# A change to a kernel

A Trainium2 kernel in raw Bass. Each change is traced through the code before it is run; then its result is given, and at the end why.

## The inputs

From the reference program:

~~~python
kernel_name = 'mk_cond_resid_d2_seqx_r2_36115d'
_drawn_inputs = setup_inputs
def setup_inputs(seed: int=0):
    np.random.seed(seed)
    _w = jnp.asarray
    def _rec_inputs():
        import jax
        import jax.numpy as jnp
        _rk = jax.random.key(seed)
        x = -7.109e-05 + 0.9999 * jax.random.normal(jax.random.fold_in(_rk, 1), (32, 128, 1024), jnp.float32)
        _lenS = 128 - jax.random.randint(jax.random.fold_in(_rk, 7), (32,), 0, max(1, 128 // 4) + 1, jnp.int32)
        _lenS2 = 128 - jax.random.randint(jax.random.fold_in(_rk, 8), (32,), 0, max(1, 128 // 4) + 1, jnp.int32)
        itok_B_1_198 = jax.random.randint(jax.random.fold_in(_rk, 11), (32,), 1, 199, jnp.int32)
        cond_1 = jax.random.uniform(jax.random.fold_in(_rk, 12), (32, 1), jnp.float32, 0.0, 1.37214)
        return (x, itok_B_1_198, cond_1)
    x, itok_B_1_198, cond_1 = _rec_inputs()
    def _L0_cond_setup():
        import jax, jax.numpy as jnp
        import numpy as np
        B, C, T = (128, 128, 1024)
        S, D = (200, 128)
        key = jax.random.key(seed)
        k1, k2, k3 = jax.random.split(key, 3)
        x = jax.random.normal(k1, (B, C, T), dtype=jnp.float32)
        conditions = jax.random.randint(k2, (B,), 0, S, dtype=jnp.int64)
        weights = jax.random.normal(k3, (S, C, D), dtype=jnp.float32) / jnp.sqrt(jnp.float32(C))
        return {'x': x, 'conditions': conditions, 'weights': weights}
    _L0_cond_all = _L0_cond_setup()
    _L0_cond_in = {k: v for k, v in _L0_cond_all.items() if k in ('weights',)}
    del _L0_cond_all
    def _L1_cond_setup():
        import jax, jax.numpy as jnp
        import numpy as np
        B, S, D_MODEL, NHEAD = (4, 1024, 1024, 16)
        HEAD_DIM = D_MODEL // NHEAD
        key = jax.random.key(seed)
        ks = jax.random.split(key, 6)
        scale = 1.0 / np.sqrt(D_MODEL)
        return {'hidden_states': jax.random.normal(ks[0], (B, S, D_MODEL), dtype=jnp.float32), 'attention_precision': jax.random.uniform(ks[1], (B, 1, 1), dtype=jnp.float32, minval=0.5, maxval=2.0), 'Wq': jax.random.normal(ks[2], (D_MODEL, D_MODEL), dtype=jnp.float32) * scale, 'Wk': jax.random.normal(ks[3], (D_MODEL, D_MODEL), dtype=jnp.float32) * scale, 'Wv': jax.random.normal(ks[4], (D_MODEL, D_MODEL), dtype=jnp.float32) * scale, 'Wo': jax.random.normal(ks[5], (D_MODEL, D_MODEL), dtype=jnp.float32) * scale}
    _L1_cond_all = _L1_cond_setup()
    _L1_cond_in = {k: v for k, v in _L1_cond_all.items() if k in ('Wq', 'Wk', 'Wv', 'Wo')}
    del _L1_cond_all
    return {'x': x, 'itok_B_1_198': itok_B_1_198, 'cond_1': cond_1, 'L0_cond_weights': _L0_cond_in['weights'], 'L1_cond_Wq': _L1_cond_in['Wq'], 'L1_cond_Wk': _L1_cond_in['Wk'], 'L1_cond_Wv': _L1_cond_in['Wv'], 'L1_cond_Wo': _L1_cond_in['Wo']}
def setup_inputs(seed=0):
    import zlib
    import numpy as np
    out = dict(_drawn_inputs(seed))
    spreads = {}
    factors = {}
    for name, (base, spread) in spreads.items():
        noise = np.random.default_rng([zlib.crc32(name.encode()), seed]).standard_normal(out[name].shape)
        drawn = base * np.exp(spread * noise) if base else spread * noise
        out[name] = jnp.asarray(drawn.astype(out[name].dtype))
    for name, factor in factors.items():
        out[name] = (out[name] * factor).astype(out[name].dtype)
    return out
~~~

## The kernel

This version passes the check below. Parts that the changes do not touch are left out, as marked.

~~~python
from contextlib import ExitStack
import numpy as np
import concourse.bass as bass
from concourse import mybir
B, S, D, H, HD = 32, 128, 1024, 16, 64
GB = 4
NG = B // GB
T = GB * S
DC = D // 128
NC = 4
NW = 200
NEG = -3.0e38
NGRP = 2 * NG
STEPS = 64
PAIR = 28
NP = B // 2
T_SEV = 64
T_ATT = T_SEV + PAIR * (NP - 2)
T_END = T_ATT + NGRP * STEPS
N_OUT = GB * 2
T_PAIR = T_END + N_OUT * DC
NPAIR = (NG - 1) * GB // 2
T_OUT = T_PAIR + NPAIR * PAIR
TICK = 4
T_START = -14
GROUP = (7, 0, 1, 2, 3, 4, 5, 6, 6, 7, 0, 1, 2, 3, 4, 5)
class At:
    def __init__(self):
        self.due = {}
    def put(self, t, item):
        self.due.setdefault(round(t * TICK), []).append(item)
    def __call__(self, tick):
        return self.due.get(tick, ())
def cond_attention(nc, x, idx, cond, w0, wq, wk, wv, wo, mask_d, ident_d, out):
    f32, f32r, i32 = mybir.dt.float32, mybir.dt.float32r, mybir.dt.int32
    ACT, ALU, AX = mybir.ActivationFunctionType, mybir.AluOpType, mybir.AxisListType.X
    pe, act, dve, pool, sp = nc.tensor, nc.scalar, nc.vector, nc.gpsimd, nc.sync
    x1_d = nc.dram_tensor("x1_scratch", [B, 128, D], f32).ap()
    xth_d = nc.dram_tensor("xth_scratch", [NG, 128, DC * T], f32).ap()
    xtl_d = nc.dram_tensor("xtl_scratch", [NG, 128, DC * T], f32).ap()
    v_d = nc.dram_tensor("v_scratch", [2, NG, 128, GB * 512], f32).ap()
    wh_d = nc.dram_tensor("wh_scratch", [4, 128, DC * 512], f32).ap()
    wl_d = nc.dram_tensor("wl_scratch", [4, 128, DC * 512], f32).ap()
    at_d = nc.dram_tensor("at_scratch", [NG, 128, DC * T], f32).ap()
    woh_d = nc.dram_tensor("woh_scratch", [8, 128, 4 * 512], f32).ap()
    wol_d = nc.dram_tensor("wol_scratch", [8, 128, 4 * 512], f32).ap()
    with ExitStack() as ctx:
        def sb(name, shape, dt=f32, where=ctx):
            return where.enter_context(nc.sbuf_tensor("t_" + name, shape, dt))
        def pb(name):
            return ctx.enter_context(nc.psum_tensor("p_" + name, [128, 512], f32))
        def sem(name):
            return ctx.enter_context(nc.semaphore(name))
# ... lines 54 to 59 left out
        XH = [sb("XH0", [128, DC, T], f32r)]
        XL = [sb("XL0", [128, DC, T], f32r)]
        WSH, WSL = [None] * 7, [None] * 7
        def slot(n, where):
            WSH[n] = sb(f"WSH{n}", [128, 4, 512], f32r, where)
            WSL[n] = sb(f"WSL{n}", [128, 4, 512], f32r, where)
        with ExitStack() as early:
            for n in range(3):
                slot(n, early)
            with nc.sbuf_tensor("t_W0a", [128, DC, 512], f32) as tile:
                W0 = [tile]
            slot(3, early)
        WH, WL = [], []
# ... lines 73 to 75 left out
        with ExitStack() as early:
            slot(4, early)
            with nc.sbuf_tensor("t_W0b", [128, DC, 512], f32) as tile:
# ... lines 79 to 84 left out
        with nc.sbuf_tensor("t_Y1", [128, DC, 256], f32) as tile:
            Y1 = tile
        with nc.sbuf_tensor("t_VV0", [128, GB, 8, 128], f32r) as tile:
            VV = [tile]
        VH = [sb("VH0", [128, GB, 512], f32r)]
        with nc.sbuf_tensor("t_R1", [128, 2, D], f32) as tile:
            R1 = tile
        VL = [sb("VL0", [128, GB, 512], f32r)]
        with ExitStack() as early:
            SH = sb("SH", [128, 4, 512], f32r, early)
            SL = sb("SL", [128, 4, 512], f32r, early)
        with ExitStack() as early:
            BH = sb("BH", [128, 4, 512], f32r, early)
            BL = sb("BL", [128, 4, 512], f32r, early)
        with nc.sbuf_tensor("t_VV1", [128, GB, 8, 128], f32r) as tile:
# ... lines 100 to 102 left out
        with ExitStack() as early:
            XR = sb("XR", [128, DC, 256], f32, early)
            with nc.sbuf_tensor("t_TS1", [128, 4, 512], f32) as tile:
                TS = [None, tile]
            GA = sb("GA", [128, 3, 512], f32, early)
            SUM = sb("SUM", [128, 3, 512], f32, early)
            VR = sb("VR", [128, 4, 512], f32, early)
            with nc.sbuf_tensor("t_TS0", [128, 4, 512], f32) as tile:
                TS[0] = tile
            PR = [sb(f"PR{n}", [128, 512], f32, early) for n in range(2)]
            PRH = sb("PRH", [128, 512], f32r, early)
            PRL = sb("PRL", [128, 512], f32r, early)
            XT = [sb(f"XT{n}", [128, D], f32, early) for n in range(3)]
# ... lines 116 to 119 left out
            wl = sb("wl", [128, 128], f32r, early)
        with nc.sbuf_tensor("t_VX", [128, GB, 512], f32) as tile:
            VX = tile
        WEH = sb("WEH", [128, 4, 512], f32r)
        with nc.sbuf_tensor("t_TB", [128, 4, 8, 32], f32) as tile:
            TB = tile
        WEL = sb("WEL", [128, 4, 512], f32r)
        PT = sb("PT", [128, GB, 256])
        xr = [sb(f"xr{n}", [128, D]) for n in range(2)]
        PP = sb("PP", [128, GB, 2, 128])
        with nc.sbuf_tensor("t_LATE", [128, 4, 512], f32) as tile:
            LATE = tile
        KH = sb("KH", [128, GB, 256], f32r)
        KL = sb("KL", [128, GB, 256], f32r)
        QH = sb("QH", [128, T], f32r)
        QL = sb("QL", [128, T], f32r)
        with nc.sbuf_tensor("t_PS", [128, 8, 2, 128], f32r) as tile:
            PS = tile
        PTH = sb("PTH", [128, GB, 256], f32r)
        PTL = sb("PTL", [128, GB, 256], f32r)
        AT = sb("AT", [128, 2, 2, 128])
        AC = sb("AC", [128, 2, 2, 128])
        with nc.sbuf_tensor("t_WR", [128, 2, 512], f32) as tile:
            WR = tile
        OH = sb("OH", [128, 512], f32r)
        OL = sb("OL", [128, 512], f32r)
        PJ = [pb(f"PJ{n}") for n in range(3)]
        SC = [pb("SC0"), pb("SC1")]
        PV2 = ctx.enter_context(nc.psum_tensor("p_PV", [128, 2, 512], f32))
        PV = [PV2[:, 0, :], PV2[:, 1, :]]
        LP = pb("LP")
        pe_q, pe_k, pe_v, pe_o = sem("q_block"), sem("k_block"), sem("v_block"), sem("o_block")
        pe_sc, pe_pv = sem("scores"), sem("values")
# ... lines 153 to 162 left out
        pe_P, act_r, dve_g = sem("v_product"), sem("v_first_product"), sem("v_gathered")
# ... lines 164 to 167 left out
        act_Y, dve_Y = sem("y_high"), sem("y_low")
        dve_s, dve_m, act_e, dve_r = sem("masked"), sem("row_max"), sem("exp"), sem("row_recip")
        pool_n, dve_t = sem("normed"), sem("p_turned")
        act_pt, pool_pt, l_P = sem("pt_high"), sem("pt_low"), sem("load_pt")
        act_c, dve_M, pool_at = sem("at_other_rows"), sem("at_own_rows"), sem("at_out")
        dve_out = sem("out_row")
        dve_ix, dve_beta, pool_z = sem("index"), sem("beta"), sem("zeroed")
        l_ix, l_ident, l_mask, l_cond = sem("load_ix"), sem("load_ident"), sem("load_mask"), sem("load_cond")
        l_x = [sem(f"load_x{n}") for n in range(4)]
        l_w0 = [sem(f"load_w0_{n}") for n in range(4)]
        l_wv = [sem(f"load_wv_chunk{n}") for n in range(12)]
        l_XH = [sem(f"load_xh{n}") for n in range(2)]
        l_XL = [sem(f"load_xl{n}") for n in range(2)]
        l_V = [sem(f"load_v{n}") for n in range(2)]
        l_y = [sem(f"load_y{n}") for n in range(2)]
        l_x1 = [sem(f"load_x1_{n}") for n in range(4)]
        s_x1 = [sem(f"store_x1_{n}") for n in range(4)]
        s_xt = [sem(f"store_xt{n}") for n in range(2)]
        s_V = [sem(f"store_v{n}") for n in range(4)]
        s_at = [sem(f"store_at{k}") for k in range(2)]
        s_out = [sem(f"store_out{n}") for n in range(4)]
        l_rows = [sem(f"load_wo_rows{n}") for n in range(4)]
        pool_T = sem("wo_sum")
        act_O, dve_O, s_O = sem("wo_high"), sem("wo_low"), sem("store_wo")
# ... lines 192 to 198 left out
        mask_at, exp_at, recip_at, norm_at, turn_at, move_at, half_at, ptl_at, other_at, own_at, at_at = (At() for _ in range(11))
        q_ev, ql_ev, kh_ev, kl_ev, v_ev, v_store, v_split = (At() for _ in range(7))
        w_high, w_low = At(), At()
        l0_load, l0_w, l0_wi, l0_wh, l0_wl, l0_xh, l0_xl, l0_a, l0_x1, l0_b, l0_X, l0_XL = (At() for _ in range(12))
        X_store, X_load, V_load, y_load, y_high, y_low = (At() for _ in range(6))
        order, bank_of, before = [], {}, {}
        def block(kind, item):
            bank_of[kind, item] = len(order) % 3
            before[kind, item] = order[-3] if len(order) >= 3 else None
            order.append((kind, item))
# ... lines 209 to 293 left out
        def quiet(cell):
            return T_ATT + 16 * cell + 21 + 9.5
# ... lines 296 to 305 left out
        for j in range(NGRP):
            t0 = T_ATT + STEPS * j
            for c in range(NC):
# ... lines 309 to 327 left out
                for k in range(2):
                    P = 2 * n + k
                    recip_at.put(a + 4 + 2 * k, P)
                    norm_at.put(a + 4.25 + 2 * k, P)
                    turn_at.put(a + 7.5 + 1.5 * k, P)
                    last = n == 4 * NGRP - 1
                    half_at.put(a + (19 if last else 22) + 0.5 * k, P)
                    ptl_at.put(a + (19.75 if last else 22.75) + 1.5 * k, P)
                    v = a + (23 if last else 27) + 4 * k
                    for z in range(2):
                        pv_at.put(v, 2 * P + z)
                    other_at.put(v + 0.75, P)
                    own_at.put(v + 1.75, P)
                    at_at.put(v + 3, P)
            if j and j != NG:
                for i in range(8):
                    X_load.put(t0 - STEPS + (12 + 5 * i if j == 1 else 24 + 4 * i if j == NG + 1 else (1, 6, 17, 22, 33, 38, 49, 54)[i]), (j, i))
            for k in range(2):
                V_load.put(t0 + (-11, 2.75)[k] if j == 0 else t0 - STEPS + (28 if j == 1 else 0.25), (j, k))
            for u in range(GB):
                v_split.put(t0 + (17, 19, 27.75, 28.75)[u] if j == 0 else t0 - STEPS + 46.5 + u + 14 * (u // 2), (j, u))
        t = T_ATT + STEPS * (NG - 1)
        for d, item in ((57, (2, 1)), (57.25, (2, 2)), (64.5, (3, 1)), (70, (3, 2)), (100, (2, 0)), (104, (3, 0))):
            W_load.put(t + d, item)
        W1_load = At()
        W1_load.put(t + 3, 0)
        for b in range(GB):
# ... lines 355 to 362 left out
        O_PLACE = (0, 1, 2, 3, 0, 1, 3, 2)
        O_load, O_add, O_split, O_fetch = At(), At(), At(), At()
        def O_cell(m):
            return quiet(19 + 5 * m // 4)
# ... lines 367 to 398 left out
        def four(tile):
            return tile.rearrange("p (k s) -> p k s", k=4)
        def x_slot(bb):
            return 3 if bb == 3 else bb % 3
        def x_tile(bb):
            if bb == 3:
                return XR[:, 0:4, :].rearrange("p d s -> p (d s)")
            return XT[x_slot(bb)][:]
        def x_uses(bb):
            return sum(x_slot(k) == x_slot(bb) for k in range(bb + 1))
        def x_prior(bb):
            return max((k for k in range(bb) if x_slot(k) == x_slot(bb)), default=None)
        def x1_stores(z):
            return sum(x_slot(k) == z for k in range(B))
        XHP, XLP = ([t[:].rearrange("p d t -> p (d t)").rearrange("p (b d t) -> p b d t", b=2, d=DC) for t in ts] for ts in (XH, XL))
        def x_place(tile, bb, chunks):
            return tile[0][:, bb % GB // 2, chunks, bb % 2 * 128:bb % 2 * 128 + 128]
        def x_chunk(tile, z, d):
            return tile[z][:, :, d, :]
        opening_banks = [LP, PV[1], SC[1], PV[0], SC[0]]
        def l0_bank(bb, h):
            return opening_banks[(2 * bb + h) % 5] if bb < GB else (LP, PV[1])[h]
        def l0_bank_before(bb, h):
            i = 2 * bb + h
            if bb < GB:
                return i - 4 if i >= 5 else 0
            return 2 * GB if bb == GB else i - 1
        def wv_load(wi):
            return wi if wi < DC else DC + (wi - DC) // 2
        def wv_tile(wi):
            half, d = divmod(wi, DC)
            k, d = divmod(d, 4)
            high, low = ((WSH[(0, 2)[k]], WSL[(0, 2)[k]]) if half == 0 else (BH, BL) if k == 0 else (WSH[6], WSL[6]))
            return high[:, d, :], low[:, d, :]
        def raw_wv(c):
            return [TS[c % 2][:, n, :] for n in range(4)]
        T_PLACE = (0, 1, 3, 2)
        T_SLOT = (4, 3, 1, 5)
        def raw_x(p, b, k):
            return XR[:, 4 * k:4 * k + 4, b * 128:(b + 1) * 128]
        def x_sum(i):
            return (four(SUM[:, 0, :]), four(SUM[:, 1, :]), raw_x(0, 1, 0), four(SUM[:, 2, :]))[i]
        S_ORDER = (1, 2, 0, 3)
        def v_operand(p, i):
            if i in (0, 2, 5):
                k, b = {0: (0, 0), 2: (1, 0), 5: (1, 1)}[i]
                return tuple(x_place(t, 2 * p + b, slice(4 * k, 4 * k + 4)) for t in (XHP, XLP))
            s = S_ORDER[{1: 0, 3: 1, 4: 2, 6: 3}[i]]
            return four(SH[:, s, :]), four(SL[:, s, :])
        def v_bank(p, i):
            which = (0, 1, 0, 1, 2, 1, 2)[i]
            return (SC[0], SC[1], PV[0])[which] if p % 2 else PJ[which]
        def v_piece(n):
            if n < 2 * GB:
                return n % GB, n // GB
            p, i = divmod(n - 2 * GB, 4)
            b, half = ((0, 0), (1, 1), (1, 0), (0, 1))[i]
            return 2 * (p + 2) + b, half
        def v_slot(n):
            return VR[:, n % 4, :]
        def x_at_(j):
            return j % 2 if j < NG else (j + 1) % 2
        OPERAND = (0, 4, 1, 5, 3, 2, 6)
        def batches(q):
            b0 = GB * GROUP[NG + 1 + q // 2] + 2 * (q % 2)
            return b0, b0 + 1
        def operand(q, i):
            if q % 2:
                halves = XH[1][:, i, :], XL[1][:, i, :]
            elif i < 4:
                halves = VH[1][:, i, :], VL[1][:, i, :]
            elif i < 6:
                halves = tuple(t[:, 2 * (i - 4):2 * (i - 4) + 2, :].rearrange("p u s -> p (u s)") for t in (PTH, PTL))
            else:
                halves = QH[:], QL[:]
            return tuple(four(h) for h in halves)
        def turned(n):
            return TB[:] if n < 58 else WR[:].rearrange("p a (b c) -> p (a b) c", b=2).rearrange("p j (u q) -> p j u q", u=8)
        def v_high(tile, u):
            return tile[:, u].rearrange("p (a b) (c e) -> p a (b c) e", b=2, c=2)[:, :, 0:4:3, :]
        def v_low(tile, u):
            return tile[:, u].rearrange("p (a b) (c e) -> p a (b c) e", b=2, c=2)[:, :, 1:3, :]
        def by_heads(rows):
            return rows.rearrange("p (a b e) -> p a b e", a=4, b=2)
        def p_half(P, low):
            u = 4 * (P % 2)
            return PS[:, u:u + 4, low, :].rearrange("p u (i q) -> p u i q", i=4)
        def p_raw(P):
            u = 4 * (P % 2)
            return PT[:].rearrange("p i (u q) -> p u i q", u=8)[:, u:u + 4]
        def w_sum(i):
            return wo_tile((0, 6, 2, 5, 4, 7, 3)[i])
        def p_bank(q, i):
            which = (0, 1, 0, 1, 2, 1, 2)[i]
            return PJ[which] if q % 2 else (LP, SC[0], SC[1])[which]
        def y_half(q, k):
            if q % 2:
                return Y1[:, 4 * k:4 * k + 4, :].rearrange("p d (b s) -> p d b s", b=2)
            return (PP[:].rearrange("p u h k -> p (u h k)"), PT[:].rearrange("p u k -> p (u k)"))[k].rearrange("p (d b s) -> p d b s", d=4, b=2)
        def sums(i):
            return (WR[:, 0, :], WR[:, 1, :], None, AT[:].rearrange("p k u s -> p (k u s)"))[i].rearrange("p (d s) -> p d s", d=4)
        def raw_operand(q, i):
            if i < 3:
                b, k = ((0, 0), (0, 1), (1, 1))[i]
                return y_half(q, k)[:, :, b, :]
            if i == 5:
                return y_half(q, 0)[:, :, 1, :]
            return sums(i - 3)
        def x1_half(q, b, half):
            tile = R1[:, b, :] if q % 2 else xr[b][:]
            return tile[:, half * 512:(half + 1) * 512]
        def out_tile(o):
            return xr[o // 2 % 2][:, 512 * (o % 2):512 * (o % 2) + 512]
        def wo_rows(place):
            return xr[place // 2][:, 512 * (place % 2):512 * (place % 2) + 512]
        def wo_tile(k):
            tiles, half = {0: ((WH[0], WL[0]), 0), 1: ((VH[0], VL[0]), 0), 2: ((WH[0], WL[0]), 1), 3: ((WEH, WEL), 0),
                           4: ((WH[1], WL[1]), 0), 5: ((XH[0], XL[0]), 0), 6: ((WH[1], WL[1]), 1), 7: ((XH[0], XL[0]), 1)}[k]
            return tuple(t[:, 4 * half:4 * half + 4, :] for t in tiles)
        def qk_piece(m):
            if m < 16:
                return PR[m % 2][:], PRH[:], PRL[:]
            return xr[m % 2][:, 0:512], OH[:], OL[:]
        def y_piece(y):
            return xr[y % 2][:].rearrange("p (d s) -> p d s", d=DC)
        def loads_of(j):
            return sum(x_at_(k) == x_at_(j) for k in range(1, j + 1) if k != NG)
        def pe_wait_bank(kind, item):
            old = before[kind, item]
            if old is None:
                return
            kind, i = old
            if kind == "q":
                pe.wait_ge(dve_q, i + 1)
            elif kind == "k":
                pe.wait_ge(dve_k, 2 * i + 2)
            elif kind == "v":
                pe.wait_ge(act_v, i + 1)
            else:
                pe.wait_ge(dve_out, i + 1)
        def three(bank, lh, ll, rh, rl, first, last, goes_on=False):
            pe.matmul(bank, lh, rh, start=first, stop=False, skip_group_check=goes_on)
            pe.matmul(bank, lh, rl, start=False, stop=False, skip_group_check=goes_on)
            return pe.matmul(bank, ll, rh, start=False, stop=last, skip_group_check=goes_on)
        def pe_plain_v(n, d):
            half, b = divmod(n, GB)
            if d == 0:
                pe_wait_bank("v", n)
            if b == 0:
                pe.wait_ge(dve_w, 8 * half + d + 1)
            if half == 0 and d % 4 == 0:
                pe.wait_ge(dve_X, 2 * b + d // 4 + 1)
            wh_, wl_ = wv_tile(8 * half + d)
            mm = three(PJ[bank_of["v", n]][:], x_place(XHP, b, d), x_place(XLP, b, d), wh_, wl_, d == 0, d == DC - 1)
            if d == DC - 1:
                mm.then_inc(pe_v, 1)
        def pe_step(kind, item, d):
# ... lines 556 to 560 left out
            if d == 0:
                pe_wait_bank(kind, item)
                if item == 0 and kind == "q":
                    pe.wait_ge(act_v, 2 * GB + NP - 3)
                    pe.wait_ge(dve_g, 5 * (NP - 3))
                if j == 0 and c < 3:
                    pe.wait_ge(l_W[n][c], 32)
# ... lines 568 to 588 left out
        def pe_v_wait(p, i):
# ... lines 590 to 596 left out
            elif i == 1:
                if k < 2:
                    pe.wait_ge(act_v, 8)
                else:
                    pe.wait_ge(dve_g, 5 * (k - 2) + 5)
            elif i == 2:
                pe.wait_ge(act_r, k + 1)
            elif i in (3, 5, 6):
                pe.wait_ge(dve_g, 5 * k + {3: 1, 5: 2, 6: 3}[i])
            if k == 0 and i in (1, 3, 4, 5):
                pe.wait_ge(dve_TL, 16)
        def pe_v_step(p, i, d):
            if d == 0:
                pe_v_wait(p, i)
            lh, ll = v_operand(p, i)
            mm = three(v_bank(p, i)[:], lh[:, d], ll[:, d], WSH[i][:, d, :], WSL[i][:, d, :], i in (0, 1, 4) and d == 0, d == 3, i in (2, 3, 5, 6))
            if d == 3:
                mm.then_inc(pe_P, 1)
        def pe_scores(U):
            n, u = divmod(U, GB)
            cols = slice(u * 128, (u + 1) * 128)
            if u == 0:
                pe.wait_ge(dve_k, 2 * n + 2)
            if U == 0:
                pe.wait_ge(act_v, 2 * GB + NP - 2)
                pe.wait_ge(dve_g, 5 * (NP - 2))
            z = u // 2
            three(SC[z][:, 256 * (u % 2):256 * (u % 2) + 256], QH[:, cols], QL[:, cols], KH[:, u, :], KL[:, u, :], True, True).then_inc(pe_sc, 1)
        def pe_values(U):
            n, u, z = U // GB, U % GB, U % 2
            j, c = divmod(n, NC)
            P = U // 2
# ... lines 629 to 653 left out
        def pe_l0_b(bb, h):
            bank = l0_bank(bb, h)
            pe.wait_ge(act_x1, 2 * bb + h + 1)
            if bb == 0 and h == 0:
                pe.wait_ge(l_ident, 16)
            for k in range(4):
                tt = h * 4 + k
                mm = pe.transpose(bank[:, k * 128:(k + 1) * 128], x_tile(bb)[:, tt * 128:(tt + 1) * 128], ident[:])
            mm.then_inc(pe_b, 1)
# ... lines 663 to 697 left out
        def pe_zeros(n):
            pe.wait_ge(pool_z, 1)
            for _ in range(n):
                pe.matmul(PJ[2][:], PRL[:, 0:128], PRL[:], start=True, stop=True)
# ... lines 702 to 723 left out
        def act_x_halves(bb, h):
            act.wait_ge(l_x[x_slot(bb)], 16 * x_uses(bb))
            if bb:
                act.wait_ge(pe_a, 2 * bb + h - 1)
            act.activation(xh[h][:], x_tile(bb)[:, h * 512:(h + 1) * 512], ACT.Copy).then_inc(act_xh, 1)
# ... lines 729 to 748 left out
        def act_sum_high(p, i):
            k, s = p - 2, S_ORDER[i]
            act.wait_ge(pool_Z, 4 * k + s + 1)
            if k == 0:
                act.wait_ge(pe_v, 8)
            else:
                act.wait_ge(pe_P, 7 * (k - 1) + (1, 3, 4, 6)[i] + 1)
            act.activation(four(SH[:, s, :]), x_sum(s), ACT.Copy).then_inc(act_S, 1)
        def act_v_out(n):
            if n < 2 * GB:
                bank = PJ[bank_of["v", n]]
                act.wait_ge(pe_v, n + 1)
            else:
                k = (n - 2 * GB) // 4
                bank = v_bank(k + 2, 0)
                act.wait_ge(pe_P, 7 * k + 3)
            if n >= 4:
                act.wait_ge(s_V[n % 4], 16 * (n // 4))
            act.activation(v_slot(n), bank[:], ACT.Copy).then_inc(act_v, 1)
        def act_program():
            for tick in range(T_START * TICK, (T_OUT + 4) * TICK):
# ... lines 770 to 779 left out
                for p in r_at(tick):
                    k = p - 2
                    act.wait_ge(pe_P, 7 * k + 1)
                    if k:
                        act.wait_ge(dve_g, 5 * k - 1)
                    else:
                        act.wait_ge(dve_TL, 16)
# ... lines 787 to 793 left out
                for j, u in v_split(tick):
                    act.wait_ge(l_V[u // 2], 16 * (j + 1))
                    if j < 2:
                        act.wait_ge(pe_P, 7 * (NP - 2))
                    else:
                        act.wait_ge(pe_pv, 16 * (j - 1))
# ... lines 800 to 813 left out
                for n in kh_ev(tick):
                    act.wait_ge(pe_k, n + 1)
                    if n:
                        act.wait_ge(pe_sc, 4 * n)
                    else:
                        act.wait_ge(pool_z, 3)
                    pj = PJ[bank_of["k", n]][:].rearrange("p (b s) -> p b s", b=GB)
                    for h in range(2):
                        r = slice(64 * h, 64 * h + 64)
                        act.activation(KH[r, :, 128 * h:128 * h + 128], pj[r], ACT.Copy).then_inc(act_k, 1)
                for n in q_ev(tick):
                    act.wait_ge(pe_q, n + 1)
                    if n:
                        act.wait_ge(pe_sc, 4 * n)
                    else:
                        for z in range(3):
# ... lines 830 to 837 left out
                for P in half_at(tick):
                    n = P // 2
                    act.wait_ge(l_P, 160 * (n + 1))
                    if n:
                        act.wait_ge(pe_pv, 4 * n)
# ... lines 843 to 845 left out
                    act.wait_ge(pe_pv, 2 * P + 2)
                    if P >= 2:
                        act.wait_ge(pool_at, P - 1)
                    act.activation(AC[0:64, k], PV2[64:128, :, 0:128], ACT.Copy).then_inc(act_c, 1)
                    act.activation(AC[64:128, k], PV2[0:64, :, 256:384], ACT.Copy).then_inc(act_c, 1)
                for y in y_high(tick):
                    act.wait_ge(l_y[y % 2], 16 * (y // 2 + 1))
                    act.wait_ge(pe_k, 4 * (NGRP - 1))
                    act.activation(XH[1][:, :, y * 128:(y + 1) * 128], y_piece(y), ACT.Copy).then_inc(act_Y, 1)
                for c, k in O_split(tick):
                    m = 8 * c + k
                    if k < 4:
                        act.wait_ge(l_rows[O_PLACE[k]], 16 * (c + 1))
# ... lines 859 to 877 left out
                for q in f_at(tick):
# ... lines 879 to 882 left out
                    else:
                        act.wait_ge(pe_sc, GB * 64)
                    act.activation(LATE[:, 0, :], p_bank(q, 0)[:], ACT.Copy).then_inc(act_f, 1)
        def dve_turn(P):
            n, k = divmod(P, 2)
            dve.wait_ge(pool_n, P + 1)
            if n == 0:
                dve.wait_ge(dve_g, 5 * (NP - 2))
            elif n == 58:
                dve.wait_ge(s_O, 32 * 32)
            elif k == 0:
                dve.wait_ge(l_P, 160 * n)
            pp = PP[:, 2 * k:2 * k + 2].rearrange("p u h (j c) -> p j (u h) c", j=4)
            dve.transpose(turned(n)[:, :, 4 * k:4 * k + 4, :], pp).then_inc(dve_t, 1)
# ... lines 897 to 913 left out
        def dve_gather(p, i):
# ... lines 915 to 917 left out
            if i == 0:
                dve.wait_ge(act_r, k + 1)
                if k:
                    dve.wait_ge(dve_g, 5 * k)
                dve.tensor_tensor(GA[:, 1, :], bank, GA[:, 0, :], ALU.add).then_inc(dve_g, 1)
            elif i == 1:
                dve.tensor_tensor(GA[:, 2, :], bank, GA[:, 0, :], ALU.add).then_inc(dve_g, 1)
            else:
                n = 2 * GB + 4 * k + i - 1
                if i == 2:
                    dve.wait_ge(dve_g, 5 * k + 2)
                dve.wait_ge(s_V[n % 4], 16 * (n // 4))
                dve.tensor_tensor(v_slot(n), bank, GA[:, (2, 0, 1)[i - 2], :], ALU.add).then_inc(dve_g, 1)
        def dve_program():
            dve.wait_ge(l_ix, 16)
# ... lines 933 to 937 left out
            for tick in range(T_START * TICK, (T_OUT + 4) * TICK):
# ... lines 939 to 983 left out
                for U in mask_at(tick):
                    n, u = divmod(U, GB)
                    bb = GROUP[n // NC] * GB + u
                    if n and u == 0:
                        dve.wait_ge(dve_t, 2 * n)
                    dve.wait_ge(pe_sc, GB * n + 2 * (u // 2) + 2)
                    if U == 0:
                        dve.wait_ge(l_mask, 16)
# ... lines 992 to 1014 left out
                for y in y_low(tick):
                    cols = slice(y * 128, (y + 1) * 128)
                    dve.wait_ge(act_Y, y + 1)
                    dve.tensor_tensor(XL[1][:, :, cols], y_piece(y), XH[1][:, :, cols].bitcast(f32), ALU.subtract).then_inc(dve_Y, 1)
                for c, k in O_split(tick - TICK):
                    m = 8 * c + k
                    dve.wait_ge(act_O, m + 1)
                    if m:
                        dve.wait_ge(dve_O, m)
                    dve.tensor_tensor(OL[:], wo_rows(O_PLACE[k]), OH[:].bitcast(f32), ALU.subtract).then_inc(dve_O, 1)
                for q, i in A_low(tick):
                    dve.wait_ge(act_A, 7 * q + i + 1)
                    ah, al = operand(q, i)
                    dve.tensor_tensor(al, raw_operand(q, i), ah.bitcast(f32), ALU.subtract).then_inc(dve_A, 1)
                for q, i in c_at(tick):
                    dve.wait_ge(pe_R, 7 * q + i + 2)
                    bank = p_bank(q, i + 1)[:]
                    if i == 0:
                        dve.wait_ge(act_f, q + 1)
                        if q:
                            dve.wait_ge(pool_x, 3 * q)
                        dve.tensor_tensor(LATE[:, 1, :], bank, LATE[:, 0, :], ALU.add).then_inc(dve_c, 1)
                    elif i == 2:
                        dve.tensor_tensor(LATE[:, 2, :], bank, LATE[:, 0, :], ALU.add).then_inc(dve_c, 1)
                    else:
                        b, half = {1: (0, 0), 3: (1, 1), 4: (1, 0), 5: (0, 1)}[i]
                        if i == 1:
                            dve.wait_ge(l_xp[q % 2], 32 * (q // 2 + 1))
                        else:
                            dve.wait_ge(pool_x, 3 * q + {3: 3, 4: 1, 5: 2}[i])
# ... lines 1045 to 1071 left out
        def pool_program():
            pool.memset(PRL[:].bitcast(f32), 0.0).then_inc(pool_z, 1)
            for tick in range(T_START * TICK, (T_OUT + 4) * TICK):
                if tick == (T_ATT - 20) * TICK:
                    pool.wait_ge(pe_b, 64)
                    pool.wait_ge(s_p, 32 * 16)
                    for z in range(3):
                        pool.wait_ge(s_x1[z], 16 * x1_stores(z))
                    pool.memset(KH[:].bitcast(f32), 0.0).then_inc(pool_z, 1)
                    pool.memset(KL[:].bitcast(f32), 0.0).then_inc(pool_z, 1)
                if tick == (T_ATT - 8) * TICK:
                    pool.wait_ge(dve_S, 4 * (NP - 2))
                    pool.memset(PT[:], 0.0).then_inc(pool_z, 1)
                for bb in l0_wi(tick):
                    pool.wait_ge(l_w0[bb % 4], 16 * (bb // 4 + 1))
                    if bb == 0:
                        pool.wait_ge(l_ident, 16)
                    pool.tensor_tensor(wr[bb % 4][:], wr[bb % 4][:], ident[:], ALU.add).then_inc(pool_wi, 1)
                for bb in l0_wl(tick):
                    pool.wait_ge(act_wh, bb + 1)
# ... lines 1092 to 1108 left out
                for P in ptl_at(tick):
                    pool.wait_ge(act_pt, P + 1)
                    pool.tensor_tensor(p_half(P, 1), p_raw(P), p_half(P, 0).bitcast(f32), ALU.subtract).then_inc(pool_pt, 1)
                for P in at_at(tick):
                    pool.wait_ge(dve_M, 2 * P + 2)
                    pool.tensor_tensor(AT[:, P % 2], AT[:, P % 2], AC[:, P % 2], ALU.add).then_inc(pool_at, 1)
                for c, k in O_add(tick):
                    left, right = ((1, 0), (3, 1), (3, 0), (2, 3))[k - 4]
                    pool.wait_ge(dve_O, 8 * c + 4)
                    if k > 4:
                        pool.wait_ge(pool_T, 4 * c + k - 4)
# ... lines 1120 to 1139 left out
                for q, i in x_at(tick):
# ... lines 1141 to 1144 left out
                    else:
                        pool.wait_ge(dve_c, 6 * q + (1, 3)[i - 1])
                    pool.tensor_tensor(x1_half(q, b, half), x1_half(q, b, half), LATE[:, i, :], ALU.add).then_inc(pool_x, 1)
        def sp_load_x(bb):
            old = x_prior(bb)
            if old is not None:
                sp.wait_ge(pe_b, 2 * old + 2)
                sp.wait_ge(s_x1[x_slot(bb)], 16 * (x_uses(bb) - 1))
            sp.dma_start(x_tile(bb), x[bb]).then_inc(l_x[x_slot(bb)], 16)
        def sp_load_w0(bb):
            z = bb % 4
            if bb == 0:
                sp.wait_ge(dve_ix, 3)
            if bb >= 4:
                sp.wait_ge(pool_wl, bb - 3)
            r = sp.value_load(ix2[0:1, bb:bb + 1], min_val=0, max_val=NW - 1)
            sp.dma_start(wr[z][:], w0[bass.ds(r, 1), :, :].rearrange("o c d -> (o c) d")).then_inc(l_w0[z], 16)
        def sp_load_wv(wi):
            half, d = divmod(wi, DC)
            sp.dma_start(W0[half][:, d, :], wv[d * 128:(d + 1) * 128, half * 512:(half + 1) * 512]).then_inc(l_wv[wv_load(wi)], 16)
        def sp_load_sums(c):
            if c >= 2:
                sp.wait_ge(dve_TL, 4 * (c - 1))
            for place in range(4):
                r0, c0 = 512 * (place // 2) + 128 * c, 512 * (place % 2)
                sp.dma_start(raw_wv(c)[place], wv[r0:r0 + 128, c0:c0 + 512]).then_inc(l_T[c % 2], 16)
        def sp_store_X(p):
            g, b = divmod(p, 2)
            sp.wait_ge(dve_X, 4 * p + 4)
            for tile, to in ((XHP, xth_d), (XLP, xtl_d)):
                src = tile[0][:, b].bitcast(f32).rearrange("p d t -> p (d t)")
                sp.dma_start(to[g][:, 2048 * b:2048 * b + 2048], src).then_inc(s_xt[b], 16)
        def sp_store_v(n):
            bb, half = v_piece(n)
            g, b = divmod(bb, GB)
            k, i = divmod(n - 2 * GB, 4)
            if n < 2 * GB:
                sp.wait_ge(act_v, n + 1)
            elif i == 0:
                sp.wait_ge(act_v, 2 * GB + k + 1)
            else:
                sp.wait_ge(dve_g, 5 * k + i + 2)
            sp.dma_start(v_d[half][g][:, b * 512:(b + 1) * 512], v_slot(n)).then_inc(s_V[n % 4], 16)
        def sp_load_qk(m):
            half, which = divmod(m // 8, 2)
            d = m % 8
            if m == 0:
                sp.wait_ge(dve_TL, 16)
            elif m == 16:
                for n in range(4):
                    sp.wait_ge(s_V[n], 16 * 16)
            elif m not in (1, 17):
                sp.wait_ge(dve_p, m - 1)
            sp.dma_start(qk_piece(m)[0], (wq, wk)[which][d * 128:(d + 1) * 128, half * 512:(half + 1) * 512]).then_inc(l_p[m % 2], 16)
        def sp_store_qk(m):
            cols = slice(m % 8 * 512, m % 8 * 512 + 512)
            raw, high, low = qk_piece(m)
            sp.wait_ge(act_p, m + 1)
            sp.dma_start(wh_d[m // 8][:, cols], high.bitcast(f32)).then_inc(s_p, 16)
            sp.wait_ge(dve_p, m + 1)
            sp.dma_start(wl_d[m // 8][:, cols], low.bitcast(f32)).then_inc(s_p, 16)
        def qk_half(n, low, cols):
            return (wh_d, wl_d)[low][n].rearrange("p (d e) -> p d e", d=DC)[:, :, cols]
        def sp_load_W(n, part):
            cols = (slice(0, 128), slice(128, 256), slice(256, 512))[part]
            for low in range(2):
                if n == 0 and low == 0 and part == 0:
                    sp.wait_ge(s_p, 32 * 16)
                if n < 2 and part == 0:
                    sp.wait_ge(pe_P, 7 * (NP - 3) + 2 * n + low + 1)
                elif n == 2 and part == 1 and low == 0:
                    sp.wait_ge(pe_q, 4 * NG)
# ... lines 1217 to 1220 left out
        def sp_load_W1():
            sp.wait_ge(s_p, 32 * 32)
            sp.wait_ge(pe_k, 4 * (NG - 1))
            for n in range(2):
                for low in range(2):
                    to = (XH[0], XL[0])[low][:, :, 128 * n:128 * n + 128].bitcast(f32)
                    sp.dma_start(to, qk_half(2 + n, low, slice(0, 128))).then_inc(l_W1, 16)
        def sp_load_X(j, i):
            z, g = x_at_(j), GROUP[j]
            if i == 0 and j == 1:
                sp.wait_ge(pe_P, 7 * (NP - 2))
                for n in range(2):
                    sp.wait_ge(s_xt[n], 32 * NG)
# ... lines 1234 to 1240 left out
        def sp_load_V(j, k):
            if j == 0:
                sp.wait_ge(dve_S, 4 * (NP - 2))
                for n in range(4):
                    sp.wait_ge(s_V[n], 16 * (15 + k))
            else:
                sp.wait_ge(pool_vl, GB * j)
            cols = slice(1024 * k, 1024 * k + 1024)
            sp.dma_start(VX[:, 2 * k:2 * k + 2, :].rearrange("p u e -> p (u e)"), v_d[j // NG][GROUP[j]][:, cols]).then_inc(l_V[k], 16)
        def sp_load_x1(o):
            b, half = turns[o]
            if o < 4:
                sp.wait_ge(dve_Y, GB)
                for z in range(3):
                    sp.wait_ge(s_x1[z], 16 * x1_stores(z))
            else:
                sp.wait_ge(s_out[o % 4], 16)
            sp.dma_start(out_tile(o), x1_d[GROUP[NG] * GB + b][:, half * 512:(half + 1) * 512]).then_inc(l_x1[o % 4], 16)
        def sp_wait_at(rounds):
            for k in range(2):
                sp.wait_ge(s_at[k], 16 * NC * rounds)
        def sp_move_p(n):
            sp.wait_ge(dve_t, 2 * n + 2)
            if n:
                sp.wait_ge(pool_pt, 2 * n)
            else:
                sp.wait_ge(pool_z, 4)
            for i in range(4):
                for j in range(i + 1):
                    src = turned(n)[32 * i:32 * i + 32, j].rearrange("a u q -> a (u q)")
                    sp.dma_start(PT[32 * j:32 * j + 32, i, :], src).then_inc(l_P, 16)
        def sp_load_y(y):
            if y == 0:
                sp.wait_ge(dve_O, 32)
                sp_wait_at(NG + 1)
            elif y >= 2:
                sp.wait_ge(dve_Y, y - 1)
            src = at_d[GROUP[NG]].rearrange("p (d t) -> p d t", d=DC)[:, :, y * 128:(y + 1) * 128]
            sp.dma_start(xr[y % 2][:].rearrange("p (d s) -> p d s", d=DC), src).then_inc(l_y[y % 2], 16)
        def sp_load_wo_rows(c, place):
            if c == 0 and place == 0:
                sp.wait_ge(dve_p, 32)
            elif c:
                sp.wait_ge(dve_O, 8 * (c - 1) + (5, 6, 8, 7)[place])
                if place in (0, 3):
                    sp.wait_ge(pool_T, 4 * (c - 1) + (3 if place == 0 else 4))
            r0, c0 = 512 * (place // 2) + 128 * c, 512 * (place % 2)
            sp.dma_start(wo_rows(place), wo[r0:r0 + 128, c0:c0 + 512]).then_inc(l_rows[place], 16)
        def sp_store_wo(c, k):
            m, cols = 8 * c + k, slice(c * 512, (c + 1) * 512)
            sp.wait_ge(act_O, m + 1)
            sp.dma_start(woh_d[k][:, cols], OH[:].bitcast(f32)).then_inc(s_O, 16)
            sp.wait_ge(dve_O, m + 1)
            sp.dma_start(wol_d[k][:, cols], OL[:].bitcast(f32)).then_inc(s_O, 16)
        def sp_load_wo(k, low):
            if k == 3 and not low:
                sp.wait_ge(s_O, 32 * 32)
                sp.wait_ge(pool_vl, GB * NGRP)
            if k == 1:
                sp.wait_ge(pe_pv, 16 * (NGRP - 1))
            elif k in (0, 2):
                sp.wait_ge(pe_q, 64)
            elif k != 3:
                sp.wait_ge(pe_k, 64)
            sp.dma_start(wo_tile(k)[low].bitcast(f32).rearrange("p d e -> p (d e)"), (woh_d, wol_d)[low][k]).then_inc(l_O[k], 16)
        def sp_load_pair(q):
            g, b = divmod(batches(q)[0], GB)
            if q == 0:
                sp.wait_ge(pool_pt, 2 * 64)
            elif q == 1:
                sp.wait_ge(pe_o, GB)
# ... lines 1312 to 1316 left out
            for k in range(2):
                to = y_half(q, k).rearrange("p d b s -> p d (b s)")
                sp.dma_start(to, src[:, 4 * k:4 * k + 4, b * 128:b * 128 + 256]).then_inc(l_yp[q % 2], 16)
        def sp_load_pair_x1(q):
            if q == 0:
                for n in range(4):
                    sp.wait_ge(s_out[n], 16 * 2)
            elif q == 1:
                sp.wait_ge(pe_o, GB)
            else:
                sp.wait_ge(s_op[q % 2], 64 * (q // 2))
            for k, bb in enumerate(batches(q)):
                tile = R1[:, k, :] if q % 2 else xr[k][:]
                sp.dma_start(tile, x1_d[bb]).then_inc(l_xp[q % 2], 16)
# ... lines 1331 to 1420 left out
_OUT = ((B, S, D), "float32")
def kernel(x, itok_B_1_198, cond_1, L0_cond_weights, L1_cond_Wq, L1_cond_Wk, L1_cond_Wv, L1_cond_Wo):
# ... lines 1423 to 1439 left out
    args = [nc.dram_tensor(n, a.shape, mybir.dt.from_np(a.dtype), kind="ExternalInput").ap() for n, a in arrays.items()]
    out = nc.dram_tensor("out", _OUT[0], mybir.dt.from_np(np.dtype(_OUT[1])), kind="ExternalOutput").ap()
# ... lines 1442 to 1445 left out
~~~

## The check

Each version is built for the chip and then run in the instruction-level simulator with its race detector on. The run must end, and the outputs must be finite and agree with the reference within bounds. A version can fail by a data race, a semaphore race, a deadlock, NaN or inf, wrong values, a read of memory that it has not written, or a refusal by the build. The simulator fills memory that was never written with NaN and refuses most reads of bytes that still belong to an earlier tile.

## Change 1, to the kernel above

~~~diff
--- before.py
+++ after.py
@@ -123,6 +123,8 @@
         WEH = sb("WEH", [128, 4, 512], f32r)
         with nc.sbuf_tensor("t_TB", [128, 4, 8, 32], f32) as tile:
             TB = tile
+            with nc.sbuf_tensor("t_PT2", [128, GB, 256], f32) as tile:
+                PT2 = tile
         WEL = sb("WEL", [128, 4, 512], f32r)
         PT = sb("PT", [128, GB, 256])
         xr = [sb(f"xr{n}", [128, D]) for n in range(2)]
@@ -179,7 +181,7 @@
         l_XH = [sem(f"load_xh{n}") for n in range(2)]
         l_XL = [sem(f"load_xl{n}") for n in range(2)]
         l_V = [sem(f"load_v{n}") for n in range(2)]
-        l_y = [sem(f"load_y{n}") for n in range(2)]
+        l_y = sem("load_y")
         l_x1 = [sem(f"load_x1_{n}") for n in range(4)]
         s_x1 = [sem(f"store_x1_{n}") for n in range(4)]
         s_xt = [sem(f"store_xt{n}") for n in range(2)]
@@ -331,14 +333,15 @@
                     norm_at.put(a + 4.25 + 2 * k, P)
                     turn_at.put(a + 7.5 + 1.5 * k, P)
                     last = n == 4 * NGRP - 1
-                    half_at.put(a + (19 if last else 22) + 0.5 * k, P)
-                    ptl_at.put(a + (19.75 if last else 22.75) + 1.5 * k, P)
-                    v = a + (23 if last else 27) + 4 * k
+                    half_at.put(a + (20 if last else 25.25) + 0.5 * k, P)
+                    ptl_at.put(a + (20.75 if last else 26) + 1.5 * k, P)
+                    v = a + (24 + 4 * k if last else 29 + 4.5 * k)
+                    own = v + (1.75 if n >= 4 * NGRP - 2 else (1.75, 8.5)[k])
                     for z in range(2):
                         pv_at.put(v, 2 * P + z)
                     other_at.put(v + 0.75, P)
-                    own_at.put(v + 1.75, P)
-                    at_at.put(v + 3, P)
+                    own_at.put(own, P)
+                    at_at.put(own + 1.25, P)
             if j and j != NG:
                 for i in range(8):
                     X_load.put(t0 - STEPS + (12 + 5 * i if j == 1 else 24 + 4 * i if j == NG + 1 else (1, 6, 17, 22, 33, 38, 49, 54)[i]), (j, i))
@@ -474,6 +477,8 @@
             return tuple(four(h) for h in halves)
         def turned(n):
             return TB[:] if n < 58 else WR[:].rearrange("p a (b c) -> p (a b) c", b=2).rearrange("p j (u q) -> p j u q", u=8)
+        def p_tile(n):
+            return PT if n % 2 == 0 else PT2 if n < 58 else xr[1][:].rearrange("p (i q) -> p i q", i=4)
         def v_high(tile, u):
             return tile[:, u].rearrange("p (a b) (c e) -> p a (b c) e", b=2, c=2)[:, :, 0:4:3, :]
         def v_low(tile, u):
@@ -485,7 +490,7 @@
             return PS[:, u:u + 4, low, :].rearrange("p u (i q) -> p u i q", i=4)
         def p_raw(P):
             u = 4 * (P % 2)
-            return PT[:].rearrange("p i (u q) -> p u i q", u=8)[:, u:u + 4]
+            return p_tile(P // 2)[:].rearrange("p i (u q) -> p u i q", u=8)[:, u:u + 4]
         def w_sum(i):
             return wo_tile((0, 6, 2, 5, 4, 7, 3)[i])
         def p_bank(q, i):
@@ -520,7 +525,7 @@
                 return PR[m % 2][:], PRH[:], PRL[:]
             return xr[m % 2][:, 0:512], OH[:], OL[:]
         def y_piece(y):
-            return xr[y % 2][:].rearrange("p (d s) -> p d s", d=DC)
+            return xr[0][:].rearrange("p (d s) -> p d s", d=DC)
         def loads_of(j):
             return sum(x_at_(k) == x_at_(j) for k in range(1, j + 1) if k != NG)
         def pe_wait_bank(kind, item):
@@ -849,7 +854,7 @@
                     act.activation(AC[0:64, k], PV2[64:128, :, 0:128], ACT.Copy).then_inc(act_c, 1)
                     act.activation(AC[64:128, k], PV2[0:64, :, 256:384], ACT.Copy).then_inc(act_c, 1)
                 for y in y_high(tick):
-                    act.wait_ge(l_y[y % 2], 16 * (y // 2 + 1))
+                    act.wait_ge(l_y, 16 * (y + 1))
                     act.wait_ge(pe_k, 4 * (NGRP - 1))
                     act.activation(XH[1][:, :, y * 128:(y + 1) * 128], y_piece(y), ACT.Copy).then_inc(act_Y, 1)
                 for c, k in O_split(tick):
@@ -1082,6 +1087,11 @@
                 if tick == (T_ATT - 8) * TICK:
                     pool.wait_ge(dve_S, 4 * (NP - 2))
                     pool.memset(PT[:], 0.0).then_inc(pool_z, 1)
+                    pool.wait_ge(dve_g, 5 * (NP - 2))
+                    pool.memset(PT2[:], 0.0).then_inc(pool_z, 1)
+                if tick == (T_END - 76) * TICK:
+                    pool.wait_ge(dve_O, 32)
+                    pool.memset(xr[1][:], 0.0).then_inc(pool_z, 1)
                 for bb in l0_wi(tick):
                     pool.wait_ge(l_w0[bb % 4], 16 * (bb // 4 + 1))
                     if bb == 0:
@@ -1261,22 +1271,24 @@
                 sp.wait_ge(s_at[k], 16 * NC * rounds)
         def sp_move_p(n):
             sp.wait_ge(dve_t, 2 * n + 2)
-            if n:
-                sp.wait_ge(pool_pt, 2 * n)
-            else:
-                sp.wait_ge(pool_z, 4)
+            if n == 0:
+                sp.wait_ge(pool_z, 5)
+            elif n >= 2:
+                sp.wait_ge(pool_pt, 2 * n - 2)
+            if n == 59:
+                sp.wait_ge(pool_z, 6)
             for i in range(4):
                 for j in range(i + 1):
                     src = turned(n)[32 * i:32 * i + 32, j].rearrange("a u q -> a (u q)")
-                    sp.dma_start(PT[32 * j:32 * j + 32, i, :], src).then_inc(l_P, 16)
+                    sp.dma_start(p_tile(n)[32 * j:32 * j + 32, i, :], src).then_inc(l_P, 16)
         def sp_load_y(y):
             if y == 0:
                 sp.wait_ge(dve_O, 32)
                 sp_wait_at(NG + 1)
-            elif y >= 2:
-                sp.wait_ge(dve_Y, y - 1)
+            else:
+                sp.wait_ge(dve_Y, y)
             src = at_d[GROUP[NG]].rearrange("p (d t) -> p d t", d=DC)[:, :, y * 128:(y + 1) * 128]
-            sp.dma_start(xr[y % 2][:].rearrange("p (d s) -> p d s", d=DC), src).then_inc(l_y[y % 2], 16)
+            sp.dma_start(y_piece(y), src).then_inc(l_y, 16)
         def sp_load_wo_rows(c, place):
             if c == 0 and place == 0:
                 sp.wait_ge(dve_p, 32)
~~~

### Trace

1. The hunks, in order.
- `PT2`, [128, GB, 256] f32 (4 KiB per partition), is opened inside the `t_TB` block; both are released before `WEL` is allocated.
- `l_y` becomes one semaphore instead of two.
- `half_at`, `ptl_at`, `pv_at`, `other_at`, `own_at` and `at_at` move later.
- New `p_tile(n)`: `PT` for even n, `PT2` for odd n below 58, `xr[1]` for 59, 61 and 63. `p_raw` reads through it.
- `y_piece` always uses `xr[0]`; the `act` wait becomes `16 * (y + 1)`.
- Pool gains two memsets: `PT2` near T_ATT - 8, and `xr[1]` at T_END - 76.
- `sp_move_p` waits for `pool_pt` 2n - 2 instead of 2n, with `pool_z` 5 for n = 0 and 6 for n = 59; its destination is `p_tile(n)`.
- `sp_load_y` waits `dve_Y` y for y ≥ 1.

2. Space and aliasing. `TB` is 4·8·32·4 = 4096 B and `PT2` is 4·256·4 = 4096 B. `WEL` is 4·512·4 = 8192 B and follows them once both are released. If allocation is a stack, TB plus PT2 exactly underlie WEL, so the peak does not grow. The f32 shapes are legal for Pool, ACT and DMA.

3. Zeroing. Question: does every tile have its lower blocks written before the first read? `pool_z` counts PRL 1, KH 2, KL 3, PT 4, PT2 5, xr[1] 6. Move 0 waits 5, so PT and PT2 are both zero; move 1 follows on the same issuing queue. Move 59 waits 6. The moves write only `j <= i` blocks, so the zeros last between uses. The PT2 memset waits `dve_g` 5·(NP-2), which `dve_turn(0)` already uses before writing TB, the neighbouring tile. The count agrees.

4. xr[1] at its memset. `dve_O` 32 means all m = 8c + k up to 31 are split, and the `O_add` work on xr rows feeds those splits. The rows are then finished. This closes.

5. The y loads. y = 0 waits `dve_O` 32; y = 1, 2, 3 wait `dve_Y` 1, 2, 3, so one load at a time is in flight on `l_y`, and `act` waits 16, 32, 48, 64. `dve_Y` y follows `act_Y` y, so both readers of xr[0] are done. Where `y_load(1)` falls among the SP items is left out, so a stall there cannot be settled.

6. Reuse of the two P tiles. For move n, the previous user of the tile is n - 2, with P = 2n - 4 and 2n - 3. `pool_pt` ≥ 2n - 2 says both low halves are done, and each followed `act_pt`. For n = 2 the wait is 2; for n = 30 it is 58. Overwriting is ordered.

7. `l_P` with two moves now allowed ahead. Each move makes 1+2+3+4 = 10 DMAs, 160 increments. ACT waits `l_P` 160·(n+1) before reading. Question: can move n + 1 supply increments while move n is incomplete? Previously `pool_pt` 2n made SP wait until move n - 1 had been consumed. That wait now reaches back one cell further.

8. An ordinary trip, n = 30. `dve_turn(60)` has k = 0 and takes the branch `elif k == 0: dve.wait_ge(l_P, 160 * n)`, so it waits 4800, the full count of moves 0 to 29. `sp_move_p(30)` waits `dve_t` 62, which follows that turn. Move 30 therefore starts only after move 29 has landed. The ordinary trips close on that DVE wait, not on SP.

9. The trip n = 58. The branches are `if n == 0`, `elif n == 58: dve.wait_ge(s_O, 32 * 32)`, `elif k == 0`. For n = 58 the second is taken, for k = 0 and for k = 1, so no wait on `l_P` 160·58 = 9280 is made. `sp_move_p(58)` waits `dve_t` 118 and `pool_pt` 114. The latter covers P up to 113, which is n = 56. Before the change it was 116, which included n = 57 and hence its landing. `pool_pt` 114 does not cover move 57.

10. Could another wait order move 57 before move 58? `s_O` concerns the wo stores, and where these stand against move 57 on SP's queue is in left-out lines. The turns need `pool_n` 117 and 118, the normed rows of cell 58. With `a` advancing 16 per cell, `norm_at` for n = 58 is a58 + 4.25 and + 6.25, while `half_at` for n = 57 is a57 + 25.25 = a58 + 9.25 and `ptl_at` a58 + 10. Pool and ACT therefore do the cell 58 work before they wait for move 57. The values and `own_at` of cell 57 are later still. No printed wait on `pool_pt` or `l_P` closes this gap. The remaining SP items between the two moves sit in `sp_program`, which is left out.

11. Consequence. ACT for P = 114 waits `l_P` ≥ 9280. Unless a left-out line orders them, moves 57 and 58 may be in flight together, and 58's increments can fill that count while part of 57 is missing from PT2. The Trainium skill's DMA page says that two DMAs in flight sharing one semaphore can pass a wait before the earlier has landed, and that DMAs on one queue are not ordered in completion. That would be a semaphore race on the wait for n = 57. From n = 59 the `k == 0` wait is back.

12. The TB/PT2 alias at the end. `sp_load_wo(3, ...)` writes WEL, and its own waits are `s_O` 1024 and `pool_vl` 64 only. PT2's last reader is ptl P = 115, moved from a57 + 24.25 to a57 + 27.5. The last `v_split` is at T_ATT + 896 + 63.5. `quiet` adds 21 + 9.5, which suggests a = 16n + 21 and puts that ptl near T_ATT + 960.5, level with the last v split. The order of `pool_vl` 64 against it is in left-out lines, so this is only possible.

13. xr[1] against the out rows. `out_tile(o)` for o = 2, 3 is xr[1]. `sp_load_x1` waits `dve_Y` 4 and `s_x1`, and nothing about P. Move 63 writes xr[1] with waits on `dve_t` 128 and `pool_pt` 124, and none on `s_out` or `dve_out`. If a = 16n + 21, ptl 127 falls near T_END + 27, while row o = 2 ends its matmuls near T_END + 24. An overlap is likely, though the placement of the x1 loads is left out. It would be a data race, met later than step 11.

14. Weighing. Zeroing, y loads and tile reuse close. The fault met first is likely at cells 57 and 58: dropping SP's wait by one cell leaves n = 58, whose turns have no `l_P` wait, with no printed `pool_pt` or `l_P` wait that separates the two groups of increments. The xr[1] overlap ranks second as a data race, the WEL overlap third. The forecast is a semaphore race on `l_P`.

Verdict before the run: it fails with a semaphore race (chance of passing: 12 in 100).

### Result

The version failed with a data race.

~~~text
RaceCondition: Single-core race (core 0)
WRITE(t_xr1) without proper synchronization with prior op WRITE(t_xr1) that updates load_x1_2 to 16, but this WRITE only waited on load_x1_2 >= 0. Both are SDMA packets (numbered per (queue, engine) ring, over the whole run, in the order their producers registered them): prior is packets on HWDGE queue of SP (qSPDynamicHW) engines 0,1,2,3,4,5,6,7,8,9,10,11,12,13,14,15 (#1344 on engine 0); current is packets on HWDGE queue of SP (qSPDynamicHW) engines 0,1,2,3,4,5,6,7,8,9,10,11,12,13,14,15 (#1349 on engine 0): the two DMAs spray these bytes over their engines differently (or the simulator does n [cut]
Prior Instruction I-2529 :  SP DMACopy wait:S[store_x1_2]>=160 out=[dt.float32@t_xr1_set:[[1024, 128], [1, 512]]] in=[dt.float32@x1_scratch_set+3408384:[[1024, 128], [1, 512]]] queue=qSPDynamicHW mode=Copy oob_is_err=True cce_op=AluOpType.bypass single_packet=False ant_dge_precooked=True  update:S[load_x1_2]+=16
Current Instruction I-2543 :  SP DMACopy wait:S[pt_low]>=124 out=[dt.float32@t_xr1_set:[[1024, 32], [1, 256]]] in=[dt.float32@t_WR_set:[[1024, 32], [1, 256]]] queue=qSPDynamicHW mode=Copy oob_is_err=True cce_op=AluOpType.bypass single_packet=False ant_dge_precooked=False  update:S[load_pt]+=16
~~~

## Trying a fix

Step 13 names it: `load_x1_2` belongs to `sp_load_x1(2)`, and `pt_low` >= 124 is 2·63 - 2 in `sp_move_p(63)`; both write `xr[1]`. Move 63 needs another tile, and both x1 loads into `xr[1]` must follow cell 61's readers. Step 11's missing wait is restored too.

~~~diff
--- before.py
+++ after.py
@@ -479,5 +479,5 @@
             return TB[:] if n < 58 else WR[:].rearrange("p a (b c) -> p (a b) c", b=2).rearrange("p j (u q) -> p j u q", u=8)
         def p_tile(n):
-            return PT if n % 2 == 0 else PT2 if n < 58 else xr[1][:].rearrange("p (i q) -> p i q", i=4)
+            return PT if n % 2 == 0 or n == 63 else PT2 if n < 58 else xr[1][:].rearrange("p (i q) -> p i q", i=4)
         def v_high(tile, u):
             return tile[:, u].rearrange("p (a b) (c e) -> p a (b c) e", b=2, c=2)[:, :, 0:4:3, :]
@@ -896,4 +896,6 @@
             elif n == 58:
                 dve.wait_ge(s_O, 32 * 32)
+                if k == 0:
+                    dve.wait_ge(l_P, 160 * n)
             elif k == 0:
                 dve.wait_ge(l_P, 160 * n)
@@ -1262,4 +1264,6 @@
             if o < 4:
                 sp.wait_ge(dve_Y, GB)
+                if o >= 2:
+                    sp.wait_ge(pool_pt, 2 * 62)
                 for z in range(3):
                     sp.wait_ge(s_x1[z], 16 * x1_stores(z))
@@ -1275,5 +1279,5 @@
                 sp.wait_ge(pool_z, 5)
             elif n >= 2:
-                sp.wait_ge(pool_pt, 2 * n - 2)
+                sp.wait_ge(pool_pt, 2 * n - (2 if n < 63 else 0))
             if n == 59:
                 sp.wait_ge(pool_z, 6)
~~~

Move 63 goes to `PT`, whose lower blocks stay zero, after `pool_pt` 126 ends cell 62's reads. The x1 loads wait for 124, which ends cell 61's. The new SP waits could deadlock if an earlier item depends on a later SP item; ring numbers #1344 and #1349 leave no room for move 62's ten DMAs between, so load 2 likely follows move 62. The WEL overlap of step 12 remains possible. Chance of passing: 77 in 100.

The patched version passed the check.

The run confirms the patch as a whole, in the simulator and not on a chip. It cures the fault: cell 63 has another tile, and both loads follow cell 61's readers. It gives up move 63's head start over cell 62. "restored" is inexact: no earlier version printed an `l_P` wait in the n = 58 branch. That hunk was not tested alone, and WEL against `PT2` has no new wait. The order of load 2 and move 62 was inferred.

## Why change 1 failed

The Trainium skill's DMA page decides the case: sharing a queue does not order two DMA writes; the second needs a wait on the first's completion. Making move 63 wait for load 2 would not help, since that load overwrites blocks that must stay zero and move 63 would destroy x1 values. Another tile was not strictly needed for the race: both x1 loads into `xr[1]` could instead follow cell 63's readers, if they were also issued after move 63, though DVE's addition of row o = 2, which waits for one of these loads, would then have to move behind its work for P = 125. A chip could return wrong values as well. In the original kernel every P tile was `PT`, which protected `xr[1]`.

The trace in hindsight. Step 13 found the collision but ranked it "met later than step 11" and called it only likely. Step 3 was false for cell 63: "the zeros last between uses" went unchecked against the other writers of `xr[1]`. Step 6 shared the omission: before move 63 the tile is used by the x1 load as well as by move 61, so "Overwriting is ordered" fails there. It also names the wrong previous user for move 59, since move 57 used `PT2`; `pool_z` 6 covers that case. Step 14's "Zeroing, y loads and tile reuse close" repeats both errors. `out_tile`, `p_tile`, `sp_load_x1` and `sp_move_p` were all printed. They showed the shared bytes, and that neither side waits for the other.

Step 11 promoted a possible gap on `l_P` to the first fault. The arithmetic of step 9 stands, but the failing run named another fault, and the patched version adds the wait. Step 12's overlap of `PT2` and WEL also remains in the patched version's allocation; the placement of its load is not printed, and neither run names it.

To carry over. When a change borrows an existing tile as a second buffer that relies on zeros written once, list every other use of that tile, also through helper functions such as `out_tile`. Check that each is ordered against the new use, that no writer destroys the zeros while they are still needed, and that the new writes destroy no data that is still to be read.
